# A change to a kernel

A Trainium2 kernel in raw Bass. Each change is traced through the code before it is run; then its result is given, and at the end why.

## The inputs

From the reference program:

~~~python
kernel_name = 'mk_perceiver_d2_seqx_r8_e969d4'
~~~

The reference program's inputs, by name, type and shape:

~~~text
x: float32 [16, 64, 256]
ctx_512: float32 [16, 128, 64]
L0_xattn_Wq: float32 [2048, 256]
L0_xattn_w_kc_q: float32 [16, 128, 192]
L0_xattn_w_kc_kv: float32 [16, 128, 64]
L0_xattn_W_qr: float32 [16, 192, 64]
L0_xattn_W_kr: float32 [16, 64, 64]
L0_xattn_Wo: float32 [256, 2048]
L0_attn_Wq: float32 [256, 256]
L0_attn_Wk: float32 [256, 256]
L0_attn_Wv: float32 [256, 256]
L0_attn_Wo: float32 [256, 256]
L0_ffn_SU_ug: float32 [256]
L0_ffn_SU_dp: float32 [1024]
L0_ffn_Wscale_ug: float32 [2048]
L0_ffn_Wscale_dp: float32 [256]
L0_ffn_W_up: float32 [1024, 256]
L0_ffn_W_gate: float32 [1024, 256]
L0_ffn_W_down: float32 [256, 1024]
L1_xattn_Wq: float32 [256, 256]
L1_xattn_Wkv_expand: float32 [512, 64]
L1_xattn_Wout: float32 [256, 256]
L1_attn_W_qkv: float32 [8192, 256]
L1_attn_W_z: float32 [4096, 256]
L1_attn_W_a: float32 [32, 256]
L1_attn_W_b: float32 [32, 256]
L1_attn_conv_w: float32 [8192, 4]
L1_attn_A_log: float32 [32]
L1_attn_dt_bias: float32 [32]
L1_attn_norm_w: float32 [128]
L1_attn_W_out: float32 [256, 4096]
L1_ffn_gate_w: float32 [32, 256]
L1_ffn_Wg: float32 [32, 96, 256]
L1_ffn_Wu: float32 [32, 96, 256]
L1_ffn_Wd: float32 [32, 256, 96]
~~~

## The kernel

This version passes the check below. Parts that the changes do not touch are left out, as marked.

~~~python
import numpy as np
import concourse.bass as bass
from concourse import mybir
from contextlib import ExitStack
F32 = mybir.dt.float32
ALU = mybir.AluOpType
ACT = mybir.ActivationFunctionType
AX = mybir.AxisListType
P = 128
B, S, D = 16, 64, 256
TILES = B * S // P
DC = D // P
# ... lines 13 to 19 left out
HK, HV, DK = 16, 32, 128
# ... lines 21 to 26 left out
def shape_constants():
# ... lines 28 to 42 left out
    had = np.array([[(-1.0) ** bin(a & b).count("1") for b in range(P)] for a in range(P)])
    put("had", had)
    put("nhad", -had)
# ... lines 46 to 83 left out
        bn = sb(root, "bn", [P, 4, 6])
# ... lines 85 to 99 left out
        def C(name, rows=P):
            o, n = CONST_AT[name]
            return con[0:rows, o:o + n]
# ... lines 103 to 122 left out
def phase1(nc, d, sb, semaphores, C, over, X, HT, PS, con, carrier, bn, mv, ve, rstd, hn, kvr, kvT, ctT, TTd, W2, weights, early, b1, q):
# ... lines 124 to 126 left out
    with ExitStack() as ctx:
# ... lines 128 to 151 left out
        with nc.Block() as block:
# ... lines 153 to 355 left out
            def _(v):
                def norm_stats(t):
# ... lines 358 to 363 left out
                    v.tensor_scalar(ve[:, p, :], mv[:, p, 1:2], 1e-5, None, ALU.add).then_inc(s["stats"], 1)
# ... lines 365 to 373 left out
                def rope(u, f):
# ... lines 375 to 386 left out
                    v.tensor_tensor(rot[:, f, 1, :], rc[:, f, :], rd[:, f, :], ALU.add).then_inc(done, 1)
# ... lines 388 to 391 left out
                    v.tensor_tensor(rot[:, f, 2, :], re[:, f, :], rf[:, f, :], ALU.add).then_inc(done, 1)
                def latent(k):
# ... lines 394 to 398 left out
                    if k == 2:
                        v.wait_ge(s["kvd"], 2)
                        v.tensor_tensor(kvT[:, :, :], kvT[:, :, :], cxr[:, :, :], ALU.add).then_inc(s["kv"], 1)
# ... lines 402 to 405 left out
                    if k == 5:
                        v.wait_ge(s["kvd"], 4)
                        v.tensor_tensor(kvr[:, :, :], kvr[:, :, :], cr[:, :, :], ALU.add).then_inc(s["kv"], 1)
                def butterfly(k):
# ... lines 410 to 419 left out
                    v.tensor_tensor(o0[:, :, 0, :], a0[:, :, 0, :], a0[:, :, 1, :], ALU.add).then_inc(s["prep"], 1)
# ... lines 421 to 437 left out
def phase2(nc, d, sb, semaphores, C, over, each, X, HT, PS, carrier, bn, mv, ve, rstd, hn, kvr, kvT, ctT, TTd, W2, weights, early, yA, acc, th, b1, q):
# ... lines 439 to 441 left out
    with ExitStack() as ctx:
# ... lines 443 to 479 left out
        with nc.Block() as block:
# ... lines 481 to 492 left out
            def _(pe):
                def fold_down():
                    for k in range(4):
                        mm = pe.matmul(PS[:, 4 + k, :], C("had"), dn[:, 2 * k:2 * k + 2, :], start=True, stop=True)
# ... lines 497 to 620 left out
                def hadamard(t):
                    p, n = at(t)
                    pe.wait_ge(s[f"hT{p}"], n * 4 + 2)
                    for c in range(DC):
                        pe.matmul(PS[:, 2 * p + 1, c * P:(c + 1) * P], C("had"), hT[:, p, 0, :], start=True, stop=False)
                        mm = pe.matmul(PS[:, 2 * p + 1, c * P:(c + 1) * P], C("nhad" if c else "had"), hT[:, p, 1, :],
# ... lines 627 to 801 left out
            def _(v):
# ... lines 803 to 810 left out
                def sums_x(t, b):
# ... lines 812 to 814 left out
                    v.tensor_reduce(r, probs_x(p, b), AX.X, ALU.add).then_inc(s[f"nr{p}"], 1)
                    v.wait_ge(s[f"nr{p}"], n * 8 + 2 * b + 1)
                    v.reciprocal(r, r).then_inc(s[f"nr{p}"], 1)
                def residual(t, q):
                    p, n = at(t)
                    v.wait_ge(s[f"out{p}"], n * 4 + q + 1)
                    v.tensor_tensor(X[:, t, :], X[:, t, :], bank(p, q % 2)[:, 0:D], ALU.add).then_inc(s[f"res{p}"], 1)
                def stats(t, q):
# ... lines 823 to 831 left out
                    v.tensor_scalar(ve[:, p, :], mv[:, p, 1:2], 1e-5, None, ALU.add).then_inc(s[f"stats{p}"], 1)
# ... lines 833 to 845 left out
                def mask_spread(t, a):
# ... lines 847 to 849 left out
                    v.tensor_tensor(x, both(p).rearrange("p (h s) -> p h s", s=S), over(C("tril" if a == 0 else "neg"), NH),
                                    ALU.mult if a == 0 else ALU.add).then_inc(sem, 1)
                    v.wait_ge(sem, at0 + 1)
                    v.tensor_reduce(mx[:, p, :], x, AX.X, ALU.max).then_inc(sem, 1)
                def sums(t, a):
# ... lines 855 to 857 left out
                    v.tensor_reduce(r, probs(p), AX.X, ALU.add).then_inc(sem, 1)
                    v.wait_ge(sem, at0 + 1)
                    v.reciprocal(r, r).then_inc(sem, 1)
                def w_conv(k):
                    for i in range(3):
# ... lines 863 to 868 left out
                        v.scalar_tensor_tensor(a0, p0, wc[:, 0, 4 * k + 2 - i:4 * k + 3 - i], a0, ALU.mult, ALU.add).then_inc(s["w_conv"], 1)
                def w_silu(k):
                    v.wait_ge(s["w_th"], k + 1)
                    v.scalar_tensor_tensor(yA[:, k, :], th[:, k % 2, :], 1.0, acc[:, k % 2, :], ALU.add, ALU.mult).then_inc(s["w_y"], 1)
                def glu(t, b):
# ... lines 874 to 876 left out
                    v.scalar_tensor_tensor(y, b2[:, p, b * 512:(b + 1) * 512], 1.0, bank(p, 1), ALU.add, ALU.mult).then_inc(s[f"fy{p}"], 1)
# ... lines 878 to 907 left out
def phase3(nc, d, sb, semaphores, C, over, each, X, HT, PS, carrier, early, yA, acc, th, bn, mv, ve, rstd, hn, wg0):
    TK = B * S
    with ExitStack() as ctx:
# ... lines 911 to 922 left out
        gm = sb(ctx, "gm", [P, 2, TILES, S])
# ... lines 924 to 931 left out
        z2 = sb(ctx, "z2", [P, TILES, 2, DK])
# ... lines 933 to 951 left out
        s = semaphores(ctx, "ab_mm ab_v ab_a ab_p ab_b ab_g ab_r win vin zin cin oin nin nws pj tap conv th y zz zt z2 u16 qq kk dg nr nm rr gj gm dps e ed et av pd "
                            "d1 sin sub d3 t16 x xs yy tu mt zs ct mss o us ms gz fz og0 og1 ogt ogs wo xa todd wof vt vc zero sx gin nst nrt nap", "p3_")
# ... lines 954 to 991 left out
        with nc.Block() as block:
# ... lines 993 to 1078 left out
            def _(pe):
                def project(h, q):
# ... lines 1081 to 1095 left out
                    elif h > 2:
                        pe.wait_ge(s["z2"], h * 4 + q - 5)
# ... lines 1098 to 1103 left out
                def project_z(j, m):
# ... lines 1105 to 1110 left out
                    elif j == 0:
                        pe.wait_ge(s["z2"], (1, 3)[m - 2])
                    elif j == LAST:
                        pe.wait_ge(s["z2"], j * 4 + max(0, m - 1))
                    elif m == 1 or m == 3:
                        pe.wait_ge(s["z2"], j * 4 + (m + 1) // 2)
# ... lines 1117 to 1124 left out
                def decay_sums(h):
                    for hv in range(2):
                        pe.wait_ge(s["gm"], h * 2 + hv + 1)
                        if hv == 0 and h == 1:
                            pe.wait_ge(s["e"], 2)
                            pe.wait_ge(s["z2"], 2)
# ... lines 1131 to 1134 left out
                        pe.matmul(PS[:, 6 + hv, :], C("after"), flat(gm[:, hv, :, :]), start=True, stop=True).then_inc(s["dps"], 1)
# ... lines 1136 to 1169 left out
                def cross(j):
                    pe.wait_ge(s["t16"], j * 64 + 64)
                    if j + 1 < HK:
                        pe.wait_ge(s["e"], j * 2 + 4)
                    else:
                        pe.wait_ge(s["xa"], j * 2 - 2)
                    for n in range(TILES):
                        for b in range(2):
                            for hv in range(2):
                                r, w = slice(64 * b, 64 * b + S), place(hv, b)
                                mm = pe.matmul(PS[w:w + S, 6 + hv, n * 2 * SUB:(n + 1) * 2 * SUB], AT[r, j % 2, hv, n, :],
                                               left(T[r, :, :, :])[:, hv * TILES + n, :, :], start=True, stop=True)
                    mm.then_inc(s["x"], 1)
                def grow(j):
                    pe.wait_ge(s["xs"], j * 3 + 2)
                    pe.wait_ge(s["u16"], j * 128 + 128)
                    for n in range(TILES):
                        for b in range(2):
                            for hv in range(2):
                                r, w = slice(64 * b, 64 * b + S), place(hv, b)
                                mm = pe.matmul(PS[r, 6 + hv, 256 + n * 2 * SUB:256 + (n + 1) * 2 * SUB], TT16[w:w + S, hv, n, :],
                                               Xs[w:w + S, hv * TILES + n, :], start=True, stop=True)
                    mm.then_inc(s["yy"], 1)
                def lower_cross(j):
                    pe.wait_ge(s["tu"], j + 1)
                    pe.wait_ge(s["todd"], j * 64 + 64)
                    for n in range(TILES):
                        for b in range(2):
                            for hv in range(2):
                                r, w = slice(64 * b, 64 * b + S), place(hv, b)
                                mm = pe.matmul(PS[w:w + S, 6 + hv, n * 2 * SUB:(n + 1) * 2 * SUB], AT[r, j % 2, hv, n, :], T[r, hv, n, 0:2 * SUB],
                                               start=True, stop=True)
                    mm.then_inc(s["x"], 1)
                def mix(j):
                    pe.wait_ge(s["pd"], j * 2 + 2)
                    if j == 0:
                        pe.wait_ge(s["z2"], 4)
                    if j + 1 < HK:
                        pe.wait_ge(s["dg"], j * 2 + 3)
                    else:
                        pe.wait_ge(s["ogs"], j * 2)
                    for n in range(TILES):
                        for b in range(2):
                            for hv in range(2):
                                r, w = slice(64 * b, 64 * b + S), place(hv, b)
                                mm = pe.matmul(PS[w:w + S, 4 + hv, n * S:(n + 1) * S], T[r, hv, n, :], PT[r, j % 2, hv, n, :],
                                               start=(n == 0), stop=(n == TILES - 1))
                    mm.then_inc(s["mt"], 2)
                def correct(j):
                    pe.wait_ge(s["xs"], j * 3 + 3)
                    pe.wait_ge(s["zs"], j + 1)
                    for n in range(TILES):
                        for b in range(2):
                            for hv in range(2):
                                w, m = place(hv, b), hv * TILES + n
                                mm = pe.matmul(PS[w:w + 2 * SUB, 4 + hv, n * S + 2 * SUB:(n + 1) * S], Xs[w:w + S, m, :], Zs[w:w + S, hv, n, :],
                                               start=False, stop=True, skip_group_check=True)
                    mm.then_inc(s["ct"], 1)
                def outs(j):
                    pe.wait_ge(s["mss"], j * 2 + 2)
                    pe.wait_ge(s["vc"], j * 2 + 2)
                    for n in range(TILES):
                        for b in range(2):
                            for hv in range(2):
                                w = slice(64 * b, 64 * b + S)
                                r = w if hv == 0 else slice(64 * (1 - b), 64 * (1 - b) + S)
                                mm = pe.matmul(PS[w, obank(hv) + n // 4, (n % 4) * P:(n % 4 + 1) * P], Ms[r, hv, n, :], V[r, hv, n, :],
                                               start=True, stop=True)
                                if n == TILES - 1 and b == 1:
                                    mm.then_inc(s["o"], 1)
                def turn_out(g, hv):
                    pe.wait_ge(s[f"og{hv}"], g + 1)
                    if hv == 1:
                        if g < LAST:
                            pe.wait_ge(s["vc"], g * 2 + 4)
                        else:
                            pe.wait_ge(s["xa"], g * 2 - 1)
                    b0 = 4 if hv == 0 else 2
                    for n in range(TILES):
                        mm = pe.transpose(PS[:, b0 + n // 4, (n % 4) * P:(n % 4 + 1) * P], dl[:, hv, n, :], C("ident"))
                    mm.then_inc(s["ogt"], 1)
                def project_out(g, m):
                    if m == 0:
                        pe.wait_ge(s["ogs"], g * 2 + 2)
                        pe.wait_ge(s["wof"], g + 1)
                        if g + 2 < HK:
                            pe.wait_ge(s["av"], g * 2 + 6)
                            pe.wait_ge(s["pd"], g * 2 + 6)
                    if m == 2 and g < LAST:
                        pe.wait_ge(s["gz"], g * 2 + 3)
                    if m == 2 and g == LAST:
                        pe.wait_ge(s["xa"], g * 2)
                    for w in range(2):
                        n = 2 * m + w
                        for hv in range(2):
                            mm = pe.matmul(PS[:, wbank(m), w * D:(w + 1) * D], ogT[:, hv, n * P:(n + 1) * P], wo[:, hv, :],
                                           start=(hv == 0), stop=(hv == 1))
                    if m % 2:
                        mm.then_inc(s["wo"], 1)
                def step(j):
                    h, g = j + 1, j - 1
                    project(h, 0)
                    project(h, 1)
                    turn_v(j, 1)
                    decay_sums(h)
# ... lines 1275 to 1285 stand in the diff
                    mix(j)
                    project_z(j, 0)
                    correct(j)
                    project(h, 7)
                    outs(j)
                    project_z(j, 1)
                    project_z(j, 2)
                    project_z(j, 3)
                    for m in range(4):
                        project_out(g, m)
                    turn_v(h, 0)
                def project_ab():
                    n = TILES - 1
                    for k in range(DC):
                        mm = pe.matmul(PS[:, 5, n * 2 * HV:(n + 1) * 2 * HV], HT[:, k, n * P:(n + 1) * P], wab[:, k, :],
                                       start=(k == 0), stop=(k == DC - 1))
                    mm.then_inc(s["ab_mm"], 1)
                project_ab()
                project(0, 1)
                project(0, 3)
                project(0, 5)
                decay_sums(0)
                scores(0)
                project(0, 6)
                project_z(0, 0)
                project(0, 7)
                project_z(0, 1)
                turn_v(0, 0)
                def first():
                    project(1, 0)
                    turn_v(0, 1)
                    project(1, 1)
                    project_z(0, 2)
                    decay_sums(1)
                    project(1, 2)
                    project_z(0, 3)
                    project(1, 3)
                    project(1, 4)
                    cross(0)
                    scores(1)
                    grow(0)
                    project(1, 5)
                    lower_cross(0)
                    mix(0)
                    project(1, 6)
                    correct(0)
                    project(1, 7)
                    outs(0)
                    turn_v(1, 0)
                def last():
                    j, g = LAST, LAST - 1
                    turn_v(j, 1)
                    project_z(j, 0)
                    turn_out(g, 0)
                    project_z(j, 1)
                    turn_out(g, 1)
                    cross(j)
                    project_z(j, 2)
                    grow(j)
                    project_out(g, 0)
                    lower_cross(j)
                    mix(j)
                    project_z(j, 3)
                    correct(j)
                    project_out(g, 1)
                    outs(j)
                    project_out(g, 2)
                    project_out(g, 3)
                first()
                for j in range(1, LAST):
                    step(j)
                last()
                turn_out(LAST, 0)
                turn_out(LAST, 1)
                for m in range(4):
                    project_out(LAST, m)
            @block.scalar
            def _(a):
                def tap(h, q):
                    c, f = q // 2, q % 2
                    if q == 0:
                        a.wait_ge(s["cin"], h * 16 + 16)
                    a.wait_ge(s["pj"], nth(h, q) + 1)
                    a.wait_ge(s["y"], nth(h, q) - 1)
                    a.activation(acc[:, flows(h, q), :], PS[:, qbank(h, q), :], ACT.Copy, scale=wc[:, h % 2, 4 * c + 3:4 * c + 4]).then_inc(s["tap"], 1)
                def tanh(h, q):
                    a.wait_ge(s["conv"], nth(h, q) * 3 + 3)
                    a.activation(th[:, flows(h, q), :], acc[:, flows(h, q), :], ACT.Tanh, scale=0.5).then_inc(s["th"], 1)
                def tanh_z(j, m):
                    a.wait_ge(s["zz"], j * 4 + m + 1)
                    if j * 4 + m >= 2:
                        a.wait_ge(s["z2"], j * 4 + m - 1)
                    a.activation(thz[:, m % 2, :], PS[:, zbank(j, m), :], ACT.Tanh, scale=0.5).then_inc(s["zt"], 1)
                def decays(h):
                    for hv in range(2):
                        a.wait_ge(s["dps"], h * 2 + hv + 1)
                        if hv == 0 and h > 0:
                            a.wait_ge(s["ed"], h * 2)
                        a.activation(E[:, hv, :, :], bank(6 + hv), ACT.Exp).then_inc(s["e"], 1)
                def keep_X(j):
                    a.wait_ge(s["x"], j * 2 + 1)
                    for c in range(2):
                        a.activation(Xs[:, :, c * SUB:(c + 1) * SUB].rearrange("p (h n) s -> p h n s", h=2),
                                     PS[:, 6:8, 0:256].rearrange("p h (n c s) -> p h n c s", c=2, s=SUB)[:, :, :, c, :], ACT.Copy,
                                     scale=C("rows")[:, c:c + 1]).then_inc(s["xs"], 1)
                def keep_lower(j):
                    a.wait_ge(s["x"], j * 2 + 2)
                    a.activation(flat2(Xs[:, :, :]).rearrange("p (h n) -> p h n", h=2), PS[:, 6:8, 0:256], ACT.Copy, scale=C("rows")[:, 2:3]).then_inc(s["xs"], 1)
                def keep_Z(j):
                    a.wait_ge(s["mt"], j * 2 + 2)
                    a.activation(matrices(Zs[:, :, :, :]), wide(4).rearrange("p (m s) -> p m s", s=S)[:, :, 2 * SUB:S],
                                 ACT.Copy).then_inc(s["zs"], 1)
                def square_o(j, hv):
                    a.wait_ge(s["o"], j * 2 + hv + 1)
                    if j > 0:
                        a.wait_ge(s["ms"], j * 4 - 3 + hv)
                    a.activation(so[:, hv, :], wide(obank(hv)), ACT.Square).then_inc(s["us"], 1)
                def keep_v(h, hv):
                    a.wait_ge(s["vt"], h * 2 + hv + 1)
                    if h > 0:
                        a.wait_ge(s["o"], h * 2 - 2 + hv + 1)
                    if hv == 0:
                        a.activation(flat(V[:, 0, :, :]), wide(2), ACT.Copy).then_inc(s["vc"], 1)
                    else:
                        a.activation(flat(V[64:P, 1, :, :]), wide(2)[0:64, :], ACT.Copy)
                        a.activation(flat(V[0:64, 1, :, :]), wide(2)[64:P, :], ACT.Copy).then_inc(s["vc"], 1)
                def swap_scale(h):
                    a.wait_ge(s["rr"], h * 7 + 5)
                    if h > 1:
                        a.wait_ge(s["mss"], h * 2 - 2)
                    a.activation(skx[64:P, h % 2, :], sk[0:64, h % 2, :], ACT.Copy)
                    a.activation(skx[0:64, h % 2, :], sk[64:P, h % 2, :], ACT.Copy).then_inc(s["sx"], 1)
                def scale_wo(g):
                    a.wait_ge(s["oin"], g * 16 + 16)
                    a.activation(wo[:, :, :], wo[:, :, :], ACT.Copy, scale=nw[:, :]).then_inc(s["wof"], 1)
                def keep_out(g, hv):
                    a.wait_ge(s["ogt"], g * 2 + hv + 1)
                    if g > 0:
                        a.wait_ge(s["wo"], g * 2)
                    a.activation(ogT[:, hv, :], wide(4 if hv == 0 else 2), ACT.Copy).then_inc(s["ogs"], 1)
                def step(j):
                    h, g = j + 1, j - 1
                    tap(h, 0)
                    tap(h, 1)
                    keep_v(j, 1)
                    tanh(h, 0)
                    tanh(h, 1)
                    tap(h, 2)
                    decays(h)
# ... lines 1435 to 1444 stand in the diff
                    keep_lower(j)
                    keep_Z(j)
                    tanh(h, 5)
                    tanh_z(j, 0)
                    tap(h, 7)
                    scale_wo(g)
                    tanh_z(j, 1)
                    square_o(j, 0)
                    tanh_z(j, 2)
                    square_o(j, 1)
                    tanh(h, 6)
                    tanh_z(j, 3)
                    swap_scale(h)
                    tanh(h, 7)
                    keep_v(h, 0)
                a.wait_ge(s["ab_v"], 2)
                a.activation(eb, bv, ACT.Exp).then_inc(s["ab_a"], 1)
                a.activation(al[:, :], al[:, :], ACT.Exp).then_inc(s["ab_a"], 1)
                tap(0, 1)
                a.activation(ea, av, ACT.Abs).then_inc(s["ab_a"], 1)
                a.wait_ge(s["ab_a"], 3)
                a.activation(ea, ea, ACT.Exp, scale=-1.0).then_inc(s["ab_a"], 1)
                a.wait_ge(s["ab_a"], 4)
                a.activation(ea, ea, ACT.Ln, bias=1.0).then_inc(s["ab_a"], 1)
                tap(0, 3)
                tanh(0, 1)
                tanh(0, 3)
                tap(0, 5)
                tanh(0, 5)
                decays(0)
                a.wait_ge(s["nin"], 16)
                a.activation(nw[:, :], nw[:, :], ACT.Copy, scale=DK ** -0.5 / 4).then_inc(s["nws"], 1)
                a.wait_ge(s["nws"], 1)
                tap(0, 6)
                tanh(0, 6)
                tanh_z(0, 0)
                tap(0, 7)
                tanh_z(0, 1)
                tanh(0, 7)
                keep_v(0, 0)
                swap_scale(0)
                def first():
                    tap(1, 0)
                    keep_v(0, 1)
                    tap(1, 1)
                    tanh(1, 0)
                    tanh_z(0, 2)
                    decays(1)
                    tap(1, 2)
                    tanh(1, 1)
                    tanh_z(0, 3)
                    tap(1, 3)
                    tanh(1, 2)
                    tap(1, 4)
                    tanh(1, 3)
                    keep_X(0)
                    tanh(1, 4)
                    tap(1, 5)
                    tanh(1, 5)
                    keep_lower(0)
                    keep_Z(0)
                    tap(1, 6)
                    tanh(1, 6)
                    swap_scale(1)
                    tap(1, 7)
                    tanh(1, 7)
                    for hv in range(2):
                        square_o(0, hv)
                    keep_v(1, 0)
                def last():
                    j, g = LAST, LAST - 1
                    keep_v(j, 1)
                    tanh_z(j, 0)
                    keep_out(g, 0)
                    tanh_z(j, 1)
                    keep_out(g, 1)
                    scale_wo(g)
                    keep_X(j)
                    tanh_z(j, 2)
                    keep_lower(j)
# ... lines 1525 to 1535 left out
            def _(g):
# ... lines 1537 to 1541 left out
                def decays(h):
                    if h > 0:
                        g.wait_ge(s["dps"], h * 2)
                    for hv in range(2):
                        g.wait_ge(s["gj"], h * 2 + 2)
                        g.tensor_tensor(gm[:, hv, :, :], over(C("upper"), TILES), each(gj[:, h % 2, :, hv], S), ALU.mult).then_inc(s["gm"], 1)
# ... lines 1548 to 1600 left out
                g.tensor_scalar(eb, eb, 1.0, None, ALU.add).then_inc(s["ab_b"], 1)
# ... lines 1602 to 1606 left out
                g.tensor_tensor(av, av, ea, ALU.add).then_inc(s["ab_p"], 1)
# ... lines 1608 to 1611 left out
                for hv in range(2):
                    g.wait_ge(s["gj"], 1)
                    g.tensor_tensor(gm[:, hv, :, :], over(C("upper"), TILES), each(gj[:, 0, :, hv], S), ALU.mult).then_inc(s["gm"], 1)
# ... lines 1615 to 1636 left out
                g.wait_ge(s["nst"], 9)
                g.tensor_tensor(rstd[:, :, 0], ve[:, :, 0], C("mhalf")[:, 0:4], ALU.pow).then_inc(s["nrt"], 1)
            @block.vector
            def _(v):
                def conv(h, q):
                    c, f = q // 2, q % 2
                    for k in range(3):
# ... lines 1644 to 1646 left out
                        if k == 0:
                            v.wait_ge(s["tap"], nth(h, q) + 1)
                        else:
                            v.wait_ge(s["conv"], nth(h, q) * 3 + k)
                        v.scalar_tensor_tensor(a0, p0, wc[:, h % 2, 4 * c + 2 - k:4 * c + 3 - k], a0, ALU.mult, ALU.add).then_inc(s["conv"], 1)
                def silu(h, q):
                    c, f = q // 2, q % 2
                    v.wait_ge(s["th"], nth(h, q) + 1)
                    if h > 0:
                        if q == 0:
                            v.wait_ge(s["kk"], h)
                        if q == 4 or q == 6:
                            v.wait_ge(s["vt"], h * 2 - 1 + (q - 4) // 2)
                    k = flows(h, q)
                    v.scalar_tensor_tensor((yA, yB)[f][:, c, :], th[:, k, :], 1.0, acc[:, k, :],
                                           ALU.add, ALU.mult).then_inc(s["y"], 1)
                def silu_z(j, m):
                    v.wait_ge(s["zt"], j * 4 + m + 1)
                    if m == 0 and j > 0:
                        v.wait_ge(s["gz"], j * 2)
                    v.scalar_tensor_tensor(z2[:, 2 * m:2 * m + 2, :, :].rearrange("p n h c -> p (n h c)"), thz[:, m % 2, :], 1.0,
                                           PS[:, zbank(j, m), :], ALU.add, ALU.mult).then_inc(s["z2"], 1)
                def norms(h):
                    v.wait_ge(s["qq"], h + 1)
                    v.tensor_tensor(dg[:, 1, :, :], bank(4), over(C("eye"), TILES), ALU.mult).then_inc(s["dg"], 1)
                    v.wait_ge(s["kk"], h + 1)
                    v.tensor_tensor(dg[:, 0, :, :], pairs(0), over(C("eye"), TILES), ALU.mult).then_inc(s["dg"], 1)
                    if h > 0:
                        v.wait_ge(s["rr"], h * 7)
                    v.wait_ge(s["dg"], h * 2 + 2)
                    v.tensor_reduce(nm[:, :], matrices(dg[:, :, :, :]), AX.X, ALU.add).then_inc(s["nr"], 1)
                    v.wait_ge(s["nr"], h + 1)
                    v.tensor_scalar(nm[:, :], nm[:, :], 4e-12, None, ALU.max).then_inc(s["nm"], 1)
                def make_A(h, hv):
                    v.wait_ge(s["kk"], h + 1)
                    if h > 1:
                        v.wait_ge(s["mt"], h * 2 - 2)
                    v.wait_ge(s["ed"], h * 2 + hv + 1)
                    v.tensor_tensor(AT[:, h % 2, hv, :, :], pairs(0), Ed[:, hv, :, :], ALU.mult).then_inc(s["av"], 1)
                def make_P(h, hv):
                    v.wait_ge(s["et"], h * 2 + hv + 1)
                    v.tensor_tensor(PT[:, h % 2, hv, :, :], pairs(1), Et[:, hv, :, :], ALU.mult).then_inc(s["pd"], 1)
                def update(j):
                    v.wait_ge(s["yy"], j + 1)
                    t = T[:, :, :, :].rearrange("p h n (a c s) -> p h n a c s", a=2, c=2)[:, :, :, :, 0, :].rearrange("p h n a s -> p h (n a) s")
                    v.tensor_tensor(t, t, PS[:, 6:8, 256:512].rearrange("p h (m s) -> p h m s", s=SUB), ALU.subtract).then_inc(s["tu"], 1)
                def keep_M(j, hv):
                    v.wait_ge(s["ct"], j + 1)
                    if hv == 1:
                        v.wait_ge(s["sx"], j + 1)
                    scale = (sk, skx)[hv]
                    v.tensor_tensor(Ms[:, hv, :, :], bank(4 + hv), each(scale[:, j % 2, :], S), ALU.mult).then_inc(s["mss"], 1)
                def residual(g, m):
                    v.wait_ge(s["wo"], g * 2 + m + 1)
                    v.tensor_tensor(X[:, 4 * m:4 * m + 4, :], X[:, 4 * m:4 * m + 4, :],
                                    PS[:, wbank(2 * m):wbank(2 * m) + 2, :].rearrange("p k (w c) -> p (k w) c", w=2), ALU.add).then_inc(s["xa"], 1)
                def sum_o(j, hv):
                    v.wait_ge(s["us"], j * 2 + hv + 1)
                    if hv == 0 and j > 0:
                        v.wait_ge(s["fz"], j * 2)
                        v.wait_ge(s["og1"], j)
                    v.tensor_reduce(ms[:, hv, :], so[:, hv, :].rearrange("p (n c) -> p n c", c=DK), AX.X, ALU.add).then_inc(s["ms"], 1)
                def gate(j, hv):
                    v.wait_ge(s["us"], j * 2 + hv + 1)
                    v.wait_ge(s["z2"], j * 4 + 4)
                    v.tensor_tensor(dl[:, hv, :, :], wide(obank(hv)).rearrange("p (n c) -> p n c", c=DK),
                                    z2[:, :, hv, :], ALU.mult).then_inc(s["gz"], 1)
                def level(j):
                    v.wait_ge(s["ms"], j * 4 + 2)
                    v.tensor_tensor(ms[:, :, :], ms[:, :, :], over(r2[:, j % 2, TILES:2 * TILES], 2), ALU.mult).then_inc(s["ms"], 1)
                    v.wait_ge(s["ms"], j * 4 + 3)
                    v.tensor_scalar(ms[:, :, :], ms[:, :, :], 1.0 / (4 * DK * DK), 1e-6, ALU.mult, ALU.add).then_inc(s["ms"], 1)
                def step(j):
                    h, g = j + 1, j - 1
                    conv(h, 0)
                    conv(h, 1)
                    silu(h, 0)
                    silu(h, 1)
                    conv(h, 2)
                    conv(h, 3)
# ... lines 1727 to 1734 stand in the diff
                    make_A(h, 0)
                    make_A(h, 1)
                    for hv in range(2):
                        keep_M(j, hv)
                    silu(h, 5)
                    silu_z(j, 0)
                    conv(h, 7)
                    make_P(h, 0)
                    make_P(h, 1)
                    silu_z(j, 1)
                    sum_o(j, 0)
                    silu_z(j, 2)
                    silu_z(j, 3)
                    gate(j, 1)
                    sum_o(j, 1)
                    level(j)
                    silu(h, 6)
                    if g >= 0:
                        residual(g, 0)
                        residual(g, 1)
                    silu(h, 7)
                    gate(j, 0)
                ps = PS[:, 5, :].rearrange("p (n h) -> p n h", n=TILES)
                v.wait_ge(s["ab_mm"], 1)
                v.tensor_tensor(av, ps[:, :, 0:HV], over(dtb[:, :], TILES), ALU.add).then_inc(s["ab_v"], 1)
                v.tensor_scalar(bv, ps[:, :, HV:2 * HV], -1.0, 80.0, ALU.mult, ALU.min).then_inc(s["ab_v"], 1)
                conv(0, 1)
                conv(0, 3)
                silu(0, 1)
                silu(0, 3)
                v.wait_ge(s["ab_b"], 1)
                v.reciprocal(ga[:, :, HV:2 * HV], eb).then_inc(s["ab_r"], 1)
                conv(0, 5)
                norms(0)
                silu(0, 5)
                conv(0, 6)
                for hv in range(2):
                    make_A(0, hv)
                silu(0, 6)
                for hv in range(2):
                    make_P(0, hv)
                silu_z(0, 0)
                conv(0, 7)
                silu_z(0, 1)
                silu(0, 7)
                def first():
                    conv(1, 0)
                    conv(1, 1)
                    silu(1, 0)
                    silu_z(0, 2)
                    conv(1, 2)
                    silu(1, 1)
                    silu_z(0, 3)
                    conv(1, 3)
                    silu(1, 2)
                    silu(1, 3)
                    conv(1, 4)
                    norms(1)
                    update(0)
                    silu(1, 4)
                    conv(1, 5)
                    silu(1, 5)
                    make_A(1, 0)
                    make_A(1, 1)
                    conv(1, 6)
                    silu(1, 6)
                    make_P(1, 0)
                    make_P(1, 1)
                    for hv in range(2):
                        keep_M(0, hv)
                    conv(1, 7)
                    silu(1, 7)
                    gate(0, 1)
                    sum_o(0, 0)
                    sum_o(0, 1)
                    level(0)
                    gate(0, 0)
                def last():
                    j, g = LAST, LAST - 1
                    silu_z(j, 0)
                    silu_z(j, 1)
                    update(j)
                    silu_z(j, 2)
                    silu_z(j, 3)
                    for hv in range(2):
                        keep_M(j, hv)
                    residual(g, 0)
                    for hv in range(2):
                        sum_o(j, hv)
                    level(j)
                    gate(j, 1)
                    gate(j, 0)
                    v.wait_ge(s["fz"], j * 2 + 2)
                    v.wait_ge(s["gz"], j * 2 + 2)
                    v.tensor_tensor(dl[:, 1, :, :], dl[:, 1, :, :], each(ms[:, 1, :], DK), ALU.mult).then_inc(s["og1"], 1)
                    residual(g, 1)
                def keep_second_out():
                    v.wait_ge(s["ogt"], LAST * 2 + 2)
                    v.wait_ge(s["wo"], LAST * 2)
                    v.tensor_copy(ogT[:, 1, :], wide(2)).then_inc(s["ogs"], 1)
                def stats(t):
                    v.bn_stats(bn[:, t, :], X[:, t, :]).then_inc(s["nst"], 1)
# ... lines 1837 to 1842 stand in the diff
                last()
                keep_second_out()
                residual(LAST, 0)
                v.wait_ge(s["xa"], LAST * 2 + 1)
                for t in range(4):
                    stats(t)
                v.wait_ge(s["nst"], 8)
                v.tensor_scalar(ve[:, :, 0], mv[:, :, 1], 1e-5, None, ALU.add).then_inc(s["nst"], 1)
                residual(LAST, 1)
                v.wait_ge(s["nrt"], 1)
                for t in range(4):
                    v.tensor_scalar(hn[:, t, :], X[:, t, :], mv[:, t, 0:1], rstd[:, t, :], ALU.subtract, ALU.mult)
def phase4(nc, d, sb, semaphores, C, over, each, X, HT, PS, carrier, bn, mv, ve, rstd, hn, wg0, out):
    HALF = TILES // 2
    N = HALF * P
    STREAM = 2 * MC
    LAG, RING = 6, 8
    REP = P // NE
    TURN, LOGIT, WEIGHT = 8, 10, 14
    with ExitStack() as ctx:
        wr = sb(ctx, "w_router", [P, DC, NE])
        wgu = sb(ctx, "wgu", [P, MC - PIECE, DC, 2, P])
        wd = sb(ctx, "wd", [P, MC, D])
        th = sb(ctx, "th4", [P, 2, N])
        act = sb(ctx, "act", [P, RING, N])
        WB = sb(ctx, "WB", [P, 2, N])
        lg = sb(ctx, "lg", [P, HALF, NE])
        lm = sb(ctx, "lm", [P, HALF])
        tot = sb(ctx, "tot", [P, HALF])
        top = sb(ctx, "top", [P, HALF, TOPK])
        rep = sb(ctx, "rep", [P, HALF, NE])
        rw = sb(ctx, "rw", [P, HALF, NE])
        rw4 = sb(ctx, "rw4", [P, HALF, NE, REP])
        s = semaphores(ctx, "wsm wdn0 wdn1 " + "".join(f"wup{c} " for c in range(1, MC // PIECE))
                            + "stats root norm turned hT lgt rt le gu th y aw wt wb dn dt res stored", "p4_")
        def acc(t):
            return PS[:, HALF + t, :]
        def turned(f, t):
            return acc(t)[:, 0:D] if f == 0 else PS[:, t // 2 * 2, t % 2 * D:(t % 2 + 1) * D]
        def logits(f):
            return PS[:, HALF:2 * HALF, D:D + NE] if f == 0 else PS[:, 2, 0:HALF * NE].rearrange("p (t e) -> p t e", t=HALF)
        def weights(f):
            return PS[:, HALF:2 * HALF, 320:320 + P] if f == 0 else PS[:, 2, :].rearrange("p (t n) -> p t n", t=HALF)
        with nc.Block() as block:
            @block.sync
            def _(sp):
                o = out.rearrange("(n b) s c -> (b s) n c", b=2)
                def store(a, b):
                    sp.wait_ge(s["res"], b)
                    sp.dma_start(o[:, a:b, :], X[:, a:b, :]).then_inc(s["stored"], 16)
                sp.dma_start(wr[:, :, :], d["moe_gate"]).then_inc(s["wsm"], 16)
                for c in range(1, MC // PIECE):
                    m = slice(c * PIECE, (c + 1) * PIECE)
                    sp.dma_start(wgu[:, (c - 1) * PIECE:c * PIECE, :, :, :], d["moe_gu"][:, m, :, :, :]).then_inc(s[f"wup{c}"], 16)
                    if c < 3:
                        m = slice((c - 1) * MC // 2, c * MC // 2)
                        sp.dma_start(wd[:, m, :], d["moe_d"][:, m, :]).then_inc(s[f"wdn{c - 1}"], 16)
                store(0, HALF)
                store(HALF, HALF + 2)
                store(HALF + 2, TILES)
                sp.wait_ge(s["stored"], 48)
            @block.tensor
            def _(pe):
                def turn(f, t):
                    if f == 1:
                        pe.wait_ge(s["norm"], (t + 2) % HALF + 1)
                        pe.wait_ge(s["y"], 2 * TURN + (2 if t < 2 else 0))
                    for c in range(DC):
                        mm = pe.transpose(turned(f, t)[:, c * P:(c + 1) * P], hn[:, t, c * P:(c + 1) * P], C("ident"))
                    mm.then_inc(s["turned"], 1)
                def route(f):
                    if f == 0:
                        pe.wait_ge(s["wsm"], 16)
                    else:
                        pe.wait_ge(s["y"], 2 * LOGIT)
                    pe.wait_ge(s["hT"], (f + 1) * HALF)
                    for t in range(HALF):
                        n = f * HALF + t
                        for k in range(DC):
                            mm = pe.matmul(logits(f)[:, t, :], HT[:, k, n * P:(n + 1) * P], wr[:, k, :], start=(k == 0), stop=(k == DC - 1))
# ... lines 1923 to 2023 left out
            def _(v):
# ... lines 2025 to 2029 left out
                def variance():
                    v.wait_ge(s["stats"], 8)
                    v.tensor_scalar(ve[:, :, 0], mv[:, :, 1], 1e-5, None, ALU.add).then_inc(s["stats"], 1)
# ... lines 2033 to 2042 left out
                def choose(f):
# ... lines 2044 to 2053 left out
                    v.tensor_reduce(tot[:, :], top[:, :, :], AX.X, ALU.add).then_inc(rt, 1)
# ... lines 2055 to 2063 left out
                def glu(i):
# ... lines 2065 to 2068 left out
                    v.scalar_tensor_tensor(y, th[:, i % 2, :], 1.0, PS[:, 2 * (i % 2), :], ALU.add, ALU.mult).then_inc(s["y"], 1)
# ... lines 2070 to 2076 left out
                def residual(f, t):
                    x = X[:, f * HALF + t, :]
                    v.wait_ge(s["dt"], f * HALF + t + 1)
                    v.tensor_tensor(x, x, acc(t)[:, 0:D], ALU.add).then_inc(s["res"], 1)
# ... lines 2081 to 2166 left out
~~~

## The check

Each version is built for the chip and then run in the instruction-level simulator with its race detector on. The run must end, and the outputs must be finite and agree with the reference within bounds. A version can fail by a data race, a semaphore race, a deadlock, NaN or inf, wrong values, a read of memory that it has not written, or a refusal by the build. The simulator fills memory that was never written with NaN and refuses most reads of bytes that still belong to an earlier tile. The race detector takes semaphore waits and drains, with what follows from them, as order. Queue order serves between TensorE's matmuls and transposes, except in the row-tile case below; on another engine it does not order a compute instruction's write after an earlier compute instruction's read, whatever the distance. It also counts as data races, when nothing orders them, two engines on one PSUM bank and 32-partition quadrant, reads included; two matmuls from different row tiles of one tiling mode into one bank and quadrant; and two Pool instructions in which different Q7 cores both read or both write the same 16 partitions, the cores being counted from each operand's start partition. A wait on an engine's compute instruction covers its earlier compute instructions. Most reads of SBUF or PSUM bytes last written under another tensor's name are refused, padding included.

## Change 1, to the kernel above

~~~diff
--- before.py
+++ after.py
@@ -1275,11 +1275,11 @@
                     project(h, 2)
                     project(h, 3)
                     turn_out(g, 0)
+                    cross(j)
                     turn_out(g, 1)
                     project(h, 4)
-                    cross(j)
+                    grow(j)
                     scores(h)
-                    grow(j)
                     project(h, 5)
                     project(h, 6)
                     lower_cross(j)
@@ -1435,10 +1435,10 @@
                     tap(h, 3)
                     keep_out(g, 0)
                     tanh(h, 2)
+                    keep_X(j)
                     tanh(h, 3)
                     tap(h, 4)
                     keep_out(g, 1)
-                    keep_X(j)
                     tanh(h, 4)
                     tap(h, 5)
                     tap(h, 6)
@@ -1727,8 +1727,8 @@
                     silu(h, 2)
                     silu(h, 3)
                     conv(h, 4)
+                    update(j)
                     norms(h)
-                    update(j)
                     silu(h, 4)
                     conv(h, 5)
                     conv(h, 6)
@@ -1837,6 +1837,8 @@
                     v.wait_ge(s["nst"], 2 * t + 1)
                     v.memset(carrier[:, :], 0.0)
                     v.bn_aggr(mv[:, t, :], bn[:, t, :]).then_inc(s["nst"], 1)
+                v.wait_ge(s["gm"], 2)
+                v.tensor_tensor_scan(z2[:, 7, 0, :], C("had").rearrange("p n -> p n"), C("nhad"), 0.0, ALU.add, ALU.mult)
                 first()
                 for j in range(1, LAST):
                     step(j)
~~~

### Trace

1. Hunks in order:
 - PE `step`: `cross(j)` moves ahead of `turn_out(g, 1)` and `project(h, 4)`. `grow(j)` moves ahead of `scores(h)`. Banks 6/7; `x`, `yy`, `t16`, `u16`, `e`.
 - Scalar `step`: `keep_X(j)` moves ahead of `tanh(h, 3)`, `tap(h, 4)` and `keep_out(g, 1)`. Xs, `xs`.
 - Vector `step`: `update(j)` moves ahead of `norms(h)`. T, dg, nm; `tu`, `dg`, `nr`.
 - Vector, after `def stats`: a wait `gm >= 2` and a `tensor_tensor_scan` into `z2[:, 7, 0, :]`, with no increment.

2. Moved `cross(j)`, data side. It waits `t16 >= j*64+64` and `e >= j*2+4`. At j=1 that is 128 and 6; decays(0), (1), (2) give e=6. Scalar issues `decays(h)` before `tap(h, 3)`, so the wait depends on nothing after cross. At j=LAST-1 the same formula holds, since h=LAST is still projected.

3. Does cross overwrite something still being read in banks 6/7? `decay_sums(h)` has already written both banks in full, so their older readers had to be finished by then. The new reader is `decays(h)`, covered by `e`. `turn_out(g, 0)` uses banks 4/5 and `turn_out(g, 1)` uses 2/3, so neither meets 6/7. `qbank` is left out; no printed line places project(h, 3) or (h, 4) in 6/7.

4. Can `turn_out(g, 1)` lose an order? Its own waits `og1 >= g+1` and `vc >= g*2+4` remain inside it. Its reader `keep_out(g, 1)` waits `ogt >= g*2+2`. Both still come before `scores(h)`.

5. `grow(j)` waits `xs >= j*3+2` and `u16 >= j*128+128`. For j=1: xs is 3 from j=0, then keep_X adds 2, giving 5 = 1*3+2. It writes columns 256:512 of banks 6/7 while keep_X has finished with 0:256, so no engine shares the bank then. The u16 issuers are left out; the printed u16 wait concerns head j, and `last()` runs grow with no scores at all.

6. Is there a cycle among the three queues? Scalar reaches keep_X after tap(h,3), keep_out(g,0) and tanh(h,2). PE has already issued project(h,3), turn_out(g,0) and cross. keep_X frees grow's xs wait. PE also passes turn_out(g,1) and project(h,4), neither needing keep_out(g,1) by a printed line. Scalar's tap(h,4) needs project(h,4), which does not sit behind grow. Vector's conv(h,4) needs tap(h,4), then update needs `yy >= j+1`, then norms needs scores(h), now after grow. scores does not follow update in PE order. The chain runs forward.

7. Xs reuse: keep_X(1) overwrites Xs, read by correct(0). Its wait on x=3 is raised by cross(1), after correct(0) on PE, so the read is covered. The xs sequence is still keep_X twice, then keep_lower: keep_lower waits x=4, from lower_cross.

8. update before norms: update writes T, which cross and grow precede through `yy`. `lower_cross` still waits tu=j+1. Norms writes dg/nm, disjoint from T. `mix(j)` waits dg=j*2+3, the first norms(h) increment; norms can run because scores(h) comes before lower_cross and mix. Bank 4's qq read is therefore still ordered before mix writes it.

9. Scan placement: its indentation puts it outside `stats`, once, after `silu(0, 7)` and before `first()`. Pool raises gm twice for head 0, and PE's `decay_sums(0)` already needed both. No wait cycle, and later gm increments only raise the value.

10. Scan operands: output [P,128], had and nhad [P,128], all SBUF starting at partition 0, so the different-quadrant hang of the VectorE page of the Trainium skill does not arise. `rearrange("p n -> p n")` changes nothing. Values: (had + state)*nhad with |had|=1 grows by at most 1 per step, at most 128: finite. The constants were read in phase 2 under the same C.

11. Does the scan damage z2 or race? silu_z(0,0) and (0,1) wrote n=0..3. `silu_z(0, 3)` writes n=6..7 later, overwriting n=7. Is that write-after-write ordered beyond queue position? `project_z(0, 3)` waits z2=3, raised by silu_z(0,2), issued after the scan; that covers the scan. Then zz, tanh_z(0,3), zt=4, silu_z(0,3). Closed. The first reader, `gate(0, 1)`, waits z2=4. No z2 count changes.

12. Weighing: no printed line yields a fault. The riskiest new access is the scan's write to z2, closed by `pe.wait_ge(s["z2"], (1, 3)[m - 2])` for m=3; cross's write to banks 6/7 is closed by `e >= j*2+4`. The remaining uncertainty is in the unprinted bank map and Pool/DMA queues. The forecast is a pass.

Verdict before the run: it passes the check (chance of passing: 77 in 100).

### Result

The version passed the check.

## Why change 1 passed

A near version failed with a data race:

~~~text
RaceCondition: Single-core race (core 0)
READ(bn) without proper synchronization with prior op WRITE(bn) which is DVE instruction #1483, but this READ is only synchronized with DVE instructions through #1482.
Prior Instruction I-15858 : DVE BNStats wait:S[p3_xa]>=31 out=[dt.float32@bn_set:[[24, 128], [1, 6]]] in=[dt.float32@X_set:[[2048, 128], [1, 256]]]  update:S[p3_nst]++1
Current Instruction I-15861 : DVE BNStatsAggregate out=[dt.float32@mv_set:[[8, 128], [1, 2]]] in=[dt.float32@bn_set:[[24, 128], [1, 6]]]  update:S[p3_nst]++1
~~~

From that version to this one:

~~~diff
--- before.py
+++ after.py
@@ -1839,5 +1839,5 @@
                     v.bn_aggr(mv[:, t, :], bn[:, t, :]).then_inc(s["nst"], 1)
                 v.wait_ge(s["gm"], 2)
-                v.tensor_tensor_scan(z2[:, 7, 0, :], C("had").rearrange("p n -> p n"), C("nhad"), 0.0, ALU.add, ALU.mult).then_inc(s["nst"],1)
+                v.tensor_tensor_scan(z2[:, 7, 0, :], C("had").rearrange("p n -> p n"), C("nhad"), 0.0, ALU.add, ALU.mult)
                 first()
                 for j in range(1, LAST):
~~~

The riskiest added line is the scan into `z2[:, 7, 0, :]`. Its bytes are overwritten later by `silu_z(0, 3)`, and two facts keep it harmless. PE's `pe.wait_ge(s["z2"], (1, 3)[m - 2])` waits for 3 at m=3. `silu_z(0, 2)`, issued after the scan, raises that count, so the chain through `zz` and `zt` orders the overwrite.

The second fact is that the scan raises no semaphore. `stats(t)` counts exactly: `bn_stats` raises `nst` to 2t+1, `v.wait_ge(s["nst"], 2 * t + 1)` holds `bn_aggr`, and that raises it to 2t+2. Four tiles give 8, and the variance step gives 9.

The near version differs only by `.then_inc(s["nst"],1)` on the scan. `nst` was then already 1 when `stats(0)` began, so the wait for 1 no longer covered the `bn_stats` of tile 0. The message names this pair: I-15858, waiting `p3_xa` >= 31 (LAST*2+1 with LAST=15), and I-15861, the aggregate reading `bn`, covered only through #1482.

The deciding rule comes from the message and the check: a same-engine read after a write needs a wait that cannot pass before this write is done, or an explicit drain. The reordered PE, Scalar and Vector calls keep their waits, and those remain satisfiable.

The trace in hindsight. The forecast was right. Step 11 decided it, closing the overwrite of `z2` with z2=3 and zt=4. Recounted: e=6 and xs=5 at j=1, x=3 and x=4, dg=5 for `mix(1)`, gm=2 from the Pool loop, and a scan bound of 128.

Step 1 noted that the scan has no increment, but no step followed what that means for `nst`, the count the near version broke. Steps 3, 5 and 6 rested partly on left-out lines: the bank map, the issuers of `u16`, and the Pool side of `og1`. The pass settles those doubts for the simulator only; the chip was not run.

To carry over. When an instruction is added ahead of a routine that waits on exact semaphore counts, check whether it raises that semaphore: one extra increment lets the first wait pass before its producer is done. If it raises none, check that a later counted instruction on the same engine orders its write before the overwrite.
